# A change to a kernel

A Trainium2 kernel in raw Bass. Each change is traced through the code before it is run; then its result is given, and at the end why.

## The inputs

From the reference program:

~~~python
kernel_name = 'mk_adaln_d2_jaxref_r8_8c1278'
~~~

The reference program's inputs, by name, type and shape:

~~~text
L0_attn_x: float32 [8, 256, 128]
L0_attn_W_dkv: float32 [128, 32]
L0_attn_W_uk: float32 [32, 512]
L0_attn_W_uv: float32 [32, 512]
L0_attn_W_dq: float32 [128, 64]
L0_attn_W_uq: float32 [64, 512]
L0_attn_W_qr: float32 [64, 256]
L0_attn_W_kr: float32 [128, 32]
L0_attn_W_out: float32 [512, 128]
L0_attn_idx_wq: float32 [128, 256]
L0_attn_idx_wk: float32 [128, 64]
L0_attn_idx_w: float32 [4]
L0_attn_raw_delta: float32 [16]
L0_ffn_wqkv: float32 [2, 128, 1536]
L0_ffn_q_scale: float32 [2, 64]
L0_ffn_k_scale: float32 [2, 64]
L0_ffn_wo: float32 [2, 512, 128]
L0_ffn_ln_g: float32 [2, 128]
L0_ffn_ln_b: float32 [2, 128]
L0_ffn_w1: float32 [2, 128, 682]
L0_ffn_b1: float32 [2, 682]
L0_ffn_w2: float32 [2, 341, 128]
L0_ffn_b2: float32 [2, 128]
L0_c: float32 [8, 128]
L0_wmod: float32 [128, 768]
L1_attn_W_qkv: float32 [384, 128]
L1_attn_b_qkv: float32 [384]
L1_attn_W_out: float32 [128, 128]
L1_attn_b_out: float32 [128]
L1_ffn_gate_w: float32 [16, 128]
L1_ffn_expert_bias: float32 [16]
L1_ffn_w_gate: float32 [16, 128, 128]
L1_ffn_w_up: float32 [16, 128, 128]
L1_ffn_w_down: float32 [16, 128, 128]
L1_ffn_shared_gate_w: float32 [128, 128]
L1_ffn_shared_up_w: float32 [128, 128]
L1_ffn_shared_down_w: float32 [128, 128]
L1_c: float32 [8, 128]
L1_wmod: float32 [128, 768]
~~~

## The kernel

This version passes the check below. Parts that the changes do not touch are left out, as marked.

~~~python
import collections
import math
from contextlib import ExitStack
import numpy as np
import concourse.bass as bass
from concourse import mybir
F32 = mybir.dt.float32
BF16 = mybir.dt.bfloat16
U32 = mybir.dt.uint32
ALU = mybir.AluOpType
ACT = mybir.ActivationFunctionType
AX = mybir.AxisListType
P = 128
B, L, D = 8, 256, 128
NS = 2
ROUNDS = B // NS
NT = L // P
H, DH, DR, DC, DQ = 8, 64, 32, 32, 64
IH = 4
LW, RANKS = 64, 32
GT = L - LW
GP = 4
NG = GT // GP
GF = DC + 2 * DR
WIN = 64
HID = 341
HC = [128, 128, 85]
E1, TOPK = 16, 8
H1, D1, HR = 16, 8, 16
WMAX = 192
EXCLUDED, FORWARD, TAKEN = -3.0e38, -1.0e30, -3.4e38
MASKED = -1.0e30
SCALE_A = float(DH + DR) ** -0.5
SCALE_1 = 1.0 / math.sqrt(D1)
ROUTE = 2.826
PACKED = {"ident": (P,), "mask_i": (LW + RANKS + WMAX,), "source": (2,), "cT": (2, B), "w_kv": (DC + DR,),
# ... lines 37 to 39 left out
PACKED_LOADS = 2
LN_AND_EXP = "natural_log_exp_and_others"
LN_SHIFT = 65536.0
def shape_constants():
# ... lines 44 to 52 left out
    rank = np.arange(LW, LW + RANKS).astype(f)[None, :] * np.tile(theta, 2)[:, None]
# ... lines 54 to 86 left out
LAYER = [("Q0", 3.5), ("Q1", 4.0), ("Q2", 3.5), ("Q3", 4.0), ("Q4", 2.5),
         ("W0", 2.5), ("W1", 3.3), ("W2", 3.3), ("W3", 3.5), ("W4", 3.0), ("W5", 2.0), ("M0", 2.2)]
SLOTS = ([("F0", 1.2), ("N0a", 1.2), ("N0b", 2.0), ("F1", 3.5), ("F2", 2.2), ("F3", 2.5), ("F4", 2.8), ("F5", 2.8),
# ... lines 90 to 99 left out
LAG = 45.0
# ... lines 101 to 119 left out
        where[s] += us
        order.append((s, name))
    return order
GATHERED = ["gscore_mm", "gathT_mm"]
EXPERT_MM = ["e_gate", "e_gate", "e_up", "e_up"]
IN_ORDER = {
    "ln_mm": ["ln_center", "ln_var"] * 6,
    "ln_act": ["ln_squared", "ln_rstd"] * 6,
    "front_mm": ["x_turned", "a_proj", "kv_proj", "a_proj", "iscore_mm", "q2_mm", "ka_turned", "q2_mm", "q_turned", "q_turned"],
    "front_act": ["xT_copied", "a_copied", "kr_abs", "a_copied", "kr_log", "a_copied", "irel", "irel", "ka_copied",
                  "q2_log", "q_latent", "qa_copied", "qb_copied", "q2_log", "q_latent", "qa_copied", "qb_copied"],
    "front_dve": ["kvsrc_ready", "ka_ready", "isummed", "top_ready"],
    "gather_pe": (["gather_mm"] * 6 + GATHERED + ["gather_mm"] * 4 + GATHERED + ["gather_mm"] * 2 + GATHERED),
# ... lines 133 to 152 left out
GROUP = {name: group for group, names in IN_ORDER.items() for name in names}
ALONE = {"x_loaded": 16, "kv_split": 5, "q_ready": 2, "idx_saved": 32, "idx_spread": 16, "gsc_saved": 48, "gsc_back0": 64,
# ... lines 155 to 158 left out
    def __init__(self, sig, s):
        self.sig, self.s, self.r, self.sent = sig, s, 0, collections.Counter()
    def at(self, name, n, r=None):
        r = self.r if r is None else r
        if name in ALONE:
            return self.sig(f"{name}{self.s}"), ALONE[name] * r + n
        group = IN_ORDER[GROUP[name]]
        if n == 0:
            r, n = r - 1, group.count(name)
        places = [i + 1 for i, other in enumerate(group) if other == name]
        return self.sig(f"{GROUP[name]}{self.s}"), len(group) * r + places[n - 1]
    def one(self, name):
        if name in ALONE:
            return self.sig(f"{name}{self.s}"), 1
        group = IN_ORDER[GROUP[name]]
        assert group[self.sent[GROUP[name]] % len(group)] == name, name
        self.sent[GROUP[name]] += 1
        return self.sig(f"{GROUP[name]}{self.s}"), 1
class Steps:
    def __init__(self, eng, sem):
        self.eng, self.sem, self.n = eng, sem, 0
    def mark(self, ins):
        ins.then_inc(self.sem, 1)
        self.n += 1
        return self.n
    def wait(self, n=None):
        self.eng.wait_ge(self.sem, self.n if n is None else n)
    def link(self, ins):
        self.mark(ins)
        self.wait()
ARENA = 12320
class Views:
    def __init__(self, base):
        def part(first, n, rows=P):
            return base[0:rows, first:first + n]
        def three(first, a, n, rows=P):
            return part(first, a * n, rows).rearrange("p (a n) -> p a n", a=a)
        def four(first, a, c, n, rows=P):
            return part(first, a * c * n, rows).rearrange("p (a c n) -> p a c n", a=a, c=c)
# ... lines 198 to 251 left out
def program(nc, A, out, idx_scratch, score_scratch):
    ctx = ExitStack()
    with ctx:
        def sb(name, shape, dt=F32):
            return ctx.enter_context(nc.sbuf_tensor(name, shape, dt))
        sems = {}
        def sig(name):
            if name not in sems:
                sems[name] = ctx.enter_context(nc.semaphore(name))
            return sems[name]
        late_loads = []
        def weight(name, shape, to):
            t = sb("w_" + name, shape)
            to.append((t[tuple(slice(None) for _ in shape)], A[name]))
            return t
# ... lines 267 to 272 left out
        def packed(name):
            first = sum(width[n] for n in list(PACKED)[:list(PACKED).index(name)])
            view = all_packed[:, first:first + width[name]]
            axes = "abc"[:len(PACKED[name])]
            return view.rearrange(f"p ({' '.join(axes)}) -> p {' '.join(axes)}", **dict(zip(axes, PACKED[name])))
# ... lines 278 to 315 left out
        def staged(first, *widths):
            ends = np.cumsum([first, *widths]).tolist()
            return [arena[1][:, a:c] for a, c in zip(ends, ends[1:])]
# ... lines 319 to 339 left out
        mask_w_bf = sb("mask_w_bf", [P, P + WMAX], BF16)
        mean_mat = sb("mean_mat", [P, P])
        center_mat = sb("center_mat", [P, P])
        eps_col = sb("eps_col", [P, 1])
        one_col = sb("one_col", [P, 1])
        shift_col = sb("shift_col", [P, 1])
        modT = sb("modT", [P, 12, B])
# ... lines 347 to 361 left out
        ps = ctx.enter_context(nc.psum_tensor("ps", [P, 8, 512], F32))
        def cols(k):
            return slice(P * k, P * k + P)
        def keys(T):
            return P if T == 0 else WMAX
        def key_cols(T):
            return slice(0, P) if T == 0 else slice(LW, L)
        def bc(ap, axis, n):
            v = ap.unsqueeze(axis)
            shape = list(v.shape)
            shape[axis] = n
            return v.broadcast_to(shape)
        def banks(s):
            return [ps[:, 4 * s + i, :] for i in range(4)]
        def before_in_gather(s, r):
            return (1 - s, r) if s else ((1 - s, r - 1) if r else None)
        block = ctx.enter_context(nc.Block())
        def sync_stream(sp, s):
# ... lines 380 to 382 left out
            for r in range(ROUNDS):
                b = NS * r + s
                of.r = r
                for name, _ in SLOTS:
# ... lines 387 to 400 left out
                    if name in ("G3", "G5", "G7"):
                        n = ("G3", "G5", "G7").index(name)
                        sp.wait_ge(*at("gsc_ready", n + 1))
                        to = score_scratch[s, n, :].rearrange("(m q c) -> q m c", q=4, c=512)
                        sp.dma_start(to, m.gsc[:, n, :]).then_inc(sig(f"gsc_saved{s}"), 16)
                    if name in ("G4", "G6", "A0"):
                        n = ("G4", "G6", "A0").index(name)
# ... lines 408 to 414 left out
                    if name in ("A2", "A4"):
                        T = (0, 1)[name == "A4"]
                        sp.wait_ge(*at("u_prob", 2 * T + 2))
                        for n in ([0] if T == 0 else [1, 2]):
                            p0 = LW if n == 0 else LW * (n - 1)
# ... lines 420 to 431 left out
        def _(sp):
# ... lines 433 to 450 left out
            for s, name in slot_order():
                assert next(streams[s]) == name
            for s in range(NS):
                sp.wait_ge(sig(f"y_stored{s}"), 16 * ROUNDS)
        def tensor_stream(pe, s):
            m, bank = mem[s], banks(s)
            mm = pe.matmul
            of = Signals(sig, s)
            at, one = of.at, of.one
            def ln_center(n, src):
                mm(bank[1][:, 0:L], center_mat[:, :], src, start=True, stop=True).then_inc(*one("ln_center"))
            def ln_var(n):
                pe.wait_ge(*at("ln_squared", n + 1))
                mm(bank[2][:, 0:L], mean_mat[:, :], m.sq, start=True, stop=True).then_inc(*one("ln_var"))
            def gather(p):
                n = p // 2
                if p == 0:
                    pe.wait_ge(*at("kv_split", 5))
                    pe.wait_ge(*at("qa_copied", 2))
                    pe.wait_ge(*at("qb_copied", 2))
                else:
                    pe.wait_ge(*at("gath_evac", 2 * p))
                pe.wait_ge(*at("hot_ready", n + 1))
                for g in (2 * p, 2 * p + 1):
                    part = slice(512 * (g % 4), 512 * (g % 4) + 512)
                    terms = [(m.kv_part[i][:, 0, :], hot[n][:, part]) for i in range(3)]
                    if n == 2:
                        terms += [(m.kv_part[i][:, 1, :], hot[3][:, part]) for i in range(3)]
                    for i, (l_, r_) in enumerate(terms):
                        last = mm(bank[g % 2][0:GF, :], l_, r_, start=(i == 0), stop=(i == len(terms) - 1))
                    last.then_inc(*one("gather_mm"))
            def gathered_scores(n):
                pe.wait_ge(*at("gath_evac", 4 * n + 4))
                if n > 0:
                    pe.wait_ge(*at("gsc_ready", n))
                for blk in range(4):
                    for q in range(4):
                        t = 64 * n + 16 * q + 4 * blk
                        c0 = RANKS * (t - 64 * n)
                        last = mm(bank[2][32 * q:32 * q + 32, P * blk:P * blk + P],
                                  m.qbT[:, t:t + GP, :].rearrange("p t h -> p (t h)"),
                                  gath[:, n % 2, c0:c0 + P], start=True, stop=True)
                last.then_inc(*one("gscore_mm"))
                if n > 0:
                    pe.wait_ge(*at("gathT_ready", n))
                for j in range(16):
                    last = pe.transpose(bank[3][:, DC * j:DC * j + DC], gath[0:DC, n % 2, P * j:P * j + P], ident[0:DC, 0:DC])
                last.then_inc(*one("gathT_mm"))
            def att_scores(u):
                T, half = u // 2, u % 2
                n = keys(T)
                if u == 0:
                    pe.wait_ge(*at("gath_evac", 12))
                else:
                    pe.wait_ge(*at("u_bias", u))
# ... lines 506 to 510 left out
                last.then_inc(*one("u_mm"))
            def turn_probs(g, u, probs, tail):
                T = u // 2
                pe.wait_ge(*at("u_prob", 4 * g + u + 1))
                if u > 0:
                    pe.wait_ge(*at("u_pt_act", 4 * g + u))
                for h in range(4):
                    last = pe.transpose(bank[2][:, cols(h)], probs[:, h, 0:P], ident[:, :])
                last.then_inc(*one("u_turned"))
                if T == 1:
                    pe.wait_ge(*at("u_out", 4 * g + u))
                    for i in range(2):
                        last = pe.transpose(bank[3][:, 256 + P * i:256 + P * i + P], tail[:, cols(i)], ident[:, :])
                    last.then_inc(*one("u_turned"))
            def values_wait(g, u):
                pe.wait_ge(*at("u_pt_act", 4 * g + u + 1))
                if u > 0:
                    pe.wait_ge(*at("u_out", 4 * g + u))
                if u >= 2:
                    pe.wait_ge(*at("u_pt_dve", 2 * g + u - 1))
            def att_values(u):
                T, PT = u // 2, m.PTa[u % 2]
                values_wait(0, u)
                for h in range(4):
                    lat = m.kvsrc[:, 0, 0:DC] if T == 0 else m.ckv_b
                    last = mm(bank[3][32 * h:32 * h + 32, 0:P], lat, PT[:, cols(h)], start=True, stop=(T == 0))
                if T == 1:
                    for h in range(4):
                        rows_ = slice(64 * (h % 2), 64 * (h % 2) + 64)
                        last = mm(bank[3][32 * h:32 * h + 32, 0:P], m.ckv_c[rows_, :], PT[rows_, 512 + P * (h // 2):640 + P * (h // 2)],
                                  start=False, stop=True)
                last.then_inc(*one("u_pv"))
            def win_scores(l, u):
                T, half = u // 2, u % 2
                n = keys(T)
                if u > 0:
                    pe.wait_ge(*at("u_bias", 4 * l + u + 4))
                for i in range(2):
                    for j in range(2):
                        rows_ = slice(DH * j, DH * j + DH)
                        last = mm(bank[j][:, n * i:n * i + n], m.qT[rows_, 2 * half + i, cols(T)],
                                  m.kT[rows_, 2 * half + i, key_cols(T)], start=True, stop=True)
                last.then_inc(*one("u_mm"))
            def win_probs(u):
                n = keys(u // 2)
                return m.probs_w[u % 3][:, 0:4 * n].rearrange("p (h n) -> p h n", h=4)
# ... lines 557 to 572 left out
            def queries_keys(l, k):
                for j in range(2):
                    mm(bank[j], m.sh[:, cols(k)], wqkv[:, l, 512 * j:512 * j + 512], start=True, stop=True).then_inc(*one("qk_mm"))
            def values(l, c):
                if c < 2:
                    last = mm(bank[2 + c], m.sh[:, LW * c:LW * c + P], wqkv[:, l, 1024:], start=True, stop=True)
                else:
                    for j in range(2):
                        last = mm(bank[2][LW * j:LW * j + LW, :], m.sh[:, L - LW:], wqkv[:, l, 1024:], start=True, stop=True)
                last.then_inc(*one("v_mm"))
            def turn_queries(l, k, to):
                pe.wait_ge(*at("q_added", 2 * l + k + 1))
                for i in range(4):
                    last = pe.transpose(bank[to][:, cols(i)], m.own[k][:, cols(i)], ident[:, :])
                last.then_inc(*one("q_turn"))
            def turn_keys(l, k, to):
                pe.wait_ge(*at("k_ready", 2 * l + k + 1))
                for i in range(4):
                    last = pe.transpose(bank[to][:, cols(i)], m.own[k][:, 512 + P * i:640 + P * i], ident[:, :])
                last.then_inc(*one("k_turn"))
            def turn_q2(k):
                pe.wait_ge(*at("q_ready", k + 1))
                pe.wait_ge(*at("q_latent", k + 1))
                if k > 0:
                    pe.wait_ge(*at("qa_copied", k))
                    pe.wait_ge(*at("qb_copied", k))
                for i in range(4):
                    pe.transpose(bank[0][:, cols(i)], m.qa[:, 2 * i:2 * i + 2, :].rearrange("p h n -> p (h n)"), ident[:, :])
                for h in range(H):
                    last = pe.transpose(bank[1 + h // 4][0:GF, cols(h % 4)], m.qb[:, h, :], ident[:, :])
                last.then_inc(*one("q_turned"))
            def experts_of(i):
                return [0] if i == 0 else list(range(4 * i - 3, 4 * i + 1))
            def expert_gates(i):
                for j, e in enumerate(experts_of(i)):
                    last = mm(bank[j // 2][:, L * (j % 2):L * (j % 2) + L], experts[:, 0, e, :], m.hT, start=True, stop=True)
                    if j % 2 or i == 0:
                        last.then_inc(*one("e_gate"))
            def expert_ups(i):
                for j, e in enumerate(experts_of(i)):
                    to = bank[1] if i == 0 else bank[2 + j // 2]
                    last = mm(to[:, L * (j % 2):L * (j % 2) + L], experts[:, 1, e, :], m.hT, start=True, stop=True)
                    if j % 2 or i == 0:
                        last.then_inc(*one("e_up"))
            def expert_downs(i):
                pe.wait_ge(*at("e_hidden", 1 if i == 0 else 2 * i + 1))
                for j, e in enumerate(experts_of(i)):
                    for k in range(NT):
                        last = mm(bank[2 + j // 2][:, 256 * (j % 2) + P * k:256 * (j % 2) + P * k + P],
                                  m.moe_h[:, L * j + P * k:L * j + P * k + P], experts[:, 2, e, :], start=True, stop=True)
                    if j % 2 or i == 0:
                        last.then_inc(*one("e_down"))
            for r in range(ROUNDS):
# ... lines 626 to 628 left out
                if (r, s) == (0, 1):
                    pe.wait_ge(sig("absorbed"), 1)
                if r > 0:
                    pe.wait_ge(*at("e_silu", 0))
                for k in range(NT):
                    last = pe.transpose(bank[0][:, cols(k)], m.x_tok[:, k, :], ident[:, :])
                last.then_inc(*one("x_turned"))
                yield "F0"
                pe.wait_ge(*at("xT_copied", 1))
                ln_center(0, m.xT)
                yield "N0a"
                if r > 0:
                    pe.wait_ge(*at("e_sum", 0))
                ln_var(0)
                yield "N0b"
                pe.wait_ge(*at("ln_out", 1))
                mm(bank[0][:, 0:L], w_ki[:, :], m.hT, start=True, stop=True)
                mm(bank[0][:, L:], w_qi[:, 0:P], m.hT, start=True, stop=True).then_inc(*one("a_proj"))
                for k in range(NT):
# ... lines 648 to 654 left out
                mm(bank[3][:, 0:L], w_qi[:, P:], m.hT, start=True, stop=True)
                mm(bank[3][0:DQ, L:], w_dq[:, :], m.hT, start=True, stop=True).then_inc(*one("a_proj"))
                yield "F1"
                pe.wait_ge(*at("a_copied", 2))
                for T in range(2):
                    n, c0 = (LW, 0) if T == 0 else (WMAX, P)
                    for i in range(2):
# ... lines 662 to 668 left out
                if (r, s) == (0, 0):
                    pe.wait_ge(sig("absorbed"), 1)
                mm(bank[3], m.cqT[:, cols(0)], w_q2[:, :], start=True, stop=True).then_inc(*one("q2_mm"))
                yield "F3"
# ... lines 673 to 678 left out
                pe.wait_ge(*at("q2_log", 1))
                pe.wait_ge(*at("q_latent", 1))
                mm(bank[3], m.cqT[:, cols(1)], w_q2[:, :], start=True, stop=True).then_inc(*one("q2_mm"))
                yield "F6"
# ... lines 683 to 708 left out
                        turn_probs(0, u, m.probs_a[u // 2][:, 4 * (u % 2):4 * (u % 2) + 4, :], m.tail_a[u % 2])
                    yield f"A{i}"
                if r == 0:
                    pe.wait_ge(sig("absorbed"), 2)
                pe.wait_ge(*at("xg_loaded", 192))
                for n in range(3):
                    last = pe.transpose(bank[2][:, cols(n)], m.xg[:, n, :], ident[:, :])
# ... lines 716 to 718 left out
                    last = mm(bank[0][:, L:], w_vo4[:, i, :], m.oTa[:, i, :], start=(i == 0), stop=(i == 1))
                last.then_inc(*one("a_out"))
                yield "A6"
                pe.wait_ge(*at("pdiag_ready", 1))
                for j in range(NG):
                    q, jj = j % 4, j // 4
                    last = mm(bank[3][32 * q:32 * q + 32, 32 * jj:32 * jj + 32], m.gathT[:, j, :],
                              m.pdiag[:, j, :, :].rearrange("p t h -> p (t h)"), start=True, stop=True)
                last.then_inc(*one("og_mm"))
                yield "A7"
                pe.wait_ge(*at("og_ready", 1))
                pe.wait_ge(*at("a_added", 1))
                for h in range(H):
                    for q in range(4):
# ... lines 733 to 741 left out
                for l in range(2):
                    if r == 0 and l == 0:
                        pe.wait_ge(sig("late_loaded"), 16 * len(late_loads))
                    pe.wait_ge(*at("shifted", 4 * l + 2))
                    queries_keys(l, 0)
                    values(l, 0)
                    yield f"Q0.{l}"
# ... lines 749 to 766 left out
                    for i in range(6):
                        if i == 0:
                            pe.wait_ge(*at("q_copied", 2 * l + 2))
                            pe.wait_ge(*at("k_copied", 2 * l + 2))
                        if i < 4:
                            win_scores(l, i)
                        if i >= 2:
                            win_values(l, i - 2)
                        if 0 < i < 5:
                            turn_probs(1 + l, i - 1, win_probs(i - 1), m.tail_w[(i - 1) % 2])
                        yield f"W{i}.{l}"
                    pe.wait_ge(*at("u_out", 4 * l + 8))
                    for i in range(4):
                        last = mm(bank[0][:, 0:L], wo[:, l, i, :], m.oT[:, i, :], start=(i == 0), stop=(i == 3))
                    last.then_inc(*one("f_o"))
                    yield f"M0.{l}"
                    pe.wait_ge(*at("shifted", 4 * l + 4))
                    ln_center(2 + l, m.sh)
                    yield f"N{2 + l}a"
                    ln_var(2 + l)
                    yield f"N{2 + l}b"
                    pe.wait_ge(*at("ln_out", 3 + l))
                    for c in range(3):
                        n, c0 = HC[c], P * c
                        to = bank[0][:, L * c:L * c + L] if c < 2 else bank[1][0:n, 0:L]
                        last = mm(to, w1[:, l, HID + c0:HID + c0 + n], m.hT, start=True, stop=True)
                        if c > 0:
                            last.then_inc(*one("f_g"))
# ... lines 795 to 805 left out
                        last = mm(bank[0][:, 0:L], w2[0:n, l, c, :], m.hh[0:n, c, :], start=(c == 0), stop=(c == 2))
                    last.then_inc(*one("f_down"))
                    yield f"M2.{l}"
                pe.wait_ge(*at("x_updated", 2))
                ln_center(4, m.xT)
                yield "N4a"
                ln_var(4)
                yield "N4b"
                pe.wait_ge(*at("ln_out", 5))
                for w, to in ((w1q, bank[0]), (w1k, bank[2])):
                    for G in range(2):
                        last = mm(to[:, L * G:L * G + L], w[:, G, :], m.hT, start=True, stop=True)
                    last.then_inc(*one("x_proj"))
                for c in range(NT):
# ... lines 820 to 822 left out
                for v in range(4):
                    G, T = v // 2, v % 2
                    if v == 0:
                        pe.wait_ge(*at("x_k", 1))
                        pe.wait_ge(*at("x_v", 1))
                    else:
                        pe.wait_ge(*at("x_neg", v))
# ... lines 830 to 843 left out
                def values1(G):
                    pe.wait_ge(*at("st_exp", 8 * G + 8))
                    for c in range(2):
                        for j in range(2):
                            for e in range(4):
                                last = mm(bank[0][32 * e:32 * e + 32, 0:L],
                                          m.v_own[:, c, j, P * G + 32 * e:P * G + 32 * e + 32], m.PT1[2 * G + c][:, e, j, :],
                                          start=(c == 0 and j == 0), stop=(c == 1 and j == 1))
                    last.then_inc(*one("x_pv"))
                for v in range(4):
# ... lines 854 to 856 left out
                        yield "X8"
                        pe.wait_ge(*at("x_o", 1))
                    if v == 0:
                        pe.wait_ge(*at("x_aug", 1))
                    else:
                        pe.wait_ge(*at("st_exp", 4 * v))
                    for j in range(2):
# ... lines 864 to 868 left out
                    yield f"X{6 + v + v // 2}"
                values1(1)
                yield "X11"
                pe.wait_ge(*at("x_o", 2))
                mm(bank[1], sum_rows[:, :], m.o1, start=True, stop=True).then_inc(*one("x_sum"))
                yield "X12"
                pe.wait_ge(*at("x_on", 1))
                for G in range(2):
                    last = mm(bank[2][:, 0:L], w1o_rows[:, G, :], m.on1[:, L * G:L * G + L], start=(G == 0), stop=(G == 1))
                last.then_inc(*one("x_out"))
                yield "X13"
                pe.wait_ge(*at("x_updated", 3))
                ln_center(5, m.xT)
                yield "N5a"
                ln_var(5)
                yield "N5b"
                pe.wait_ge(*at("ln_out", 6))
                for k in range(NT):
                    mm(bank[3][:, E1 * k:E1 * k + E1], m.hT[:, cols(k)], gate_w[:, :], start=True, stop=True)
                for k in range(NT):
# ... lines 889 to 893 left out
                for i in range(1, 6):
# ... lines 895 to 897 left out
                    if i < 5:
                        if i == 1:
                            pe.wait_ge(*at("e_hidden", 1))
                        else:
                            pe.wait_ge(*at("e_silu", 2 * i - 1))
                        expert_gates(i)
                        pe.wait_ge(*at("e_sum", i))
# ... lines 905 to 933 left out
        def scalar_stream(act, st, s):
# ... lines 935 to 937 left out
            def copy(dst, src):
                return act.activation(dst, src, ACT.Copy)
            def ln_square(n):
                act.wait_ge(*at("ln_center", n + 1))
                act.activation(m.sq, bank[1][:, 0:L], ACT.Square).then_inc(*one("ln_squared"))
            def ln_rstd(n):
                act.wait_ge(*at("ln_var", n + 1))
                st.link(act.activation(m.rstd, bank[2][:, 0:L], ACT.Ln, bias=eps_col[:, :]))
                act.activation(m.rstd, m.rstd, ACT.Exp, scale=-0.5).then_inc(*one("ln_rstd"))
            def split_copy(i, src, n):
                if n > 0:
                    act.wait_ge(*at("kv_split", n))
                copy(m.kv_part[i], src).then_inc(*one("kv_split"))
            def query_parts(k):
# ... lines 952 to 956 left out
                else:
                    act.wait_ge(*at("q_ready", k))
                    act.wait_ge(*at("q_turned", k))
                st.link(act.activation(q_abs, raw, ACT.Abs))
# ... lines 961 to 964 left out
                copy(m.qa[:, :, 0:DC], lat)
                copy(m.qb[:, :, 0:DC], lat).then_inc(*one("q_latent"))
            def queries_out(k):
                act.wait_ge(*at("q_turned", k + 1))
                copy(m.qaT[:, :, cols(k)], bank[0].rearrange("p (i n) -> p i n", i=4)).then_inc(*one("qa_copied"))
                t0, t1, p0 = (0, LW, LW) if k == 0 else (LW, GT, 0)
                for i in range(2):
                    src = bank[1 + i][0:GF, :].rearrange("p (h t) -> p t h", h=4)[:, p0:P, :]
                    ins = copy(m.qbT[:, t0:t1, 4 * i:4 * i + 4], src)
                ins.then_inc(*one("qb_copied"))
            def gathered_out(n):
                act.wait_ge(*at("gscore_mm", n + 1))
                copy(m.gsc[:, n, :], bank[2]).then_inc(*one("gsc_ready"))
                act.wait_ge(*at("gathT_mm", n + 1))
                copy(m.gathT[:, 16 * n:16 * n + 16, :], bank[3].rearrange("p (j c) -> p j c", c=DC)).then_inc(*one("gathT_ready"))
            def turned_out(g, u, dst):
                act.wait_ge(*at("u_turned", 6 * g + (1, 2, 3, 5)[u]))
                if u >= 2:
                    act.wait_ge(*at("u_pv", 4 * g + u - 1))
                copy(dst[:, 0:512], bank[2]).then_inc(*one("u_pt_act"))
            def squares(l, k):
                for j in (1, 0):
                    if j == 1:
                        act.wait_ge(*at("qk_mm", 4 * l + 2 * k + 2))
                    else:
                        act.wait_ge(*at("qk_parts", 4 * l + 2 * k + 1))
                    act.activation(m.squares[k][:, 512 * j:512 * j + 512], bank[j], ACT.Square).then_inc(*one("qk_squared"))
            def values_out(l, c):
                act.wait_ge(*at("v_mm", 3 * l + c + 1))
                copy(m.v[:, c, :], bank[2 + c % 2]).then_inc(*one("v_copied"))
            def rescale(l, k):
                act.wait_ge(*at("ssq_ready", 2 * l + k + 1))
                st.link(act.activation(rs[s][:, k, :], ssq[s][:, k, :], ACT.Ln, scale=LN_SHIFT))
                act.activation(rs[s][:, k, :], rs[s][:, k, :], ACT.Exp, scale=-0.5, bias=shift_col[:, :]).then_inc(*one("rs_ready"))
            def queries_turned(l, k, at_):
                act.wait_ge(*at("q_turn", 2 * l + k + 1))
                copy(m.qT[:, :, cols(k)], bank[at_].rearrange("p (i n) -> p i n", i=4)).then_inc(*one("q_copied"))
            def keys_turned(l, k, at_):
                act.wait_ge(*at("k_turn", 2 * l + k + 1))
                copy(m.kT[:, :, cols(k)], bank[at_].rearrange("p (i n) -> p i n", i=4)).then_inc(*one("k_copied"))
            for r in range(ROUNDS):
# ... lines 1006 to 1184 left out
                act.wait_ge(*at("e_gate", 1))
                act.activation(m.moe_g[:, 0:L], bank[0][:, 0:L], ACT.Silu).then_inc(*one("e_silu"))
                act.preload_act_table_set(LN_AND_EXP)
                yield "E0"
                for i in range(1, 6):
# ... lines 1190 to 1200 left out
                    if i < 5:
                        for j in range(2):
                            act.wait_ge(*at("e_gate", 2 * i + j))
                            if j == 0:
                                act.wait_ge(*at("e_hidden", 2 * i - 1))
                            act.activation(m.moe_g[:, 512 * j:512 * j + 512], bank[j], ACT.Silu).then_inc(*one("e_silu"))
                        act.preload_act_table_set(LN_AND_EXP)
                    yield f"E{i}"
                yield "E6"
        @block.scalar
        def _(act):
# ... lines 1212 to 1222 left out
            act.wait_ge(sig("cols_set"), 4)
            streams = [scalar_stream(act, st, s) for s in range(NS)]
            order = slot_order()
            for i, (s, name) in enumerate(order):
                if i == order.index((0, "F1")):
                    act.wait_ge(sig("absorbed"), 1)
                    for j in range(4):
                        part = slice(32 * j, 32 * j + 32)
                        ins = act.activation(w_vo4[part, :, :], w_vo[part, j::4, :], ACT.Copy)
                    ins.then_inc(sig("absorbed"), 1)
                assert next(streams[s]) == name
        def vector_stream(dve, st, s):
            m, bank = mem[s], banks(s)
            of = Signals(sig, s)
            at, one = of.at, of.one
            def ln_scaled(n, dst, scale, bias):
                dve.wait_ge(*at("ln_rstd", n + 1))
                st.link(dve.tensor_tensor(dst, bank[1][:, 0:L], m.rstd, ALU.mult))
                dve.tensor_scalar(dst, dst, scale, bias, ALU.mult, ALU.add).then_inc(*one("ln_out"))
            def modulated(n, dst, c):
                ln_scaled(n, dst, modT[:, c, b:b + 1], modT[:, c - 1, b:b + 1])
            def shift():
                dve.tensor_copy(m.sh[0:64, :], m.fT[0:64, :]).then_inc(*one("shifted"))
                dve.tensor_copy(m.sh[64:P, 1:L], m.fT[64:P, 0:L - 1]).then_inc(*one("shifted"))
            def normed(g, u, probs, tail):
                dve.wait_ge(*at("u_exp", 4 * g + u + 1))
                st.link(dve.reciprocal(rl[s][:, u, :], ls[s][:, u, :]))
                part = probs[:, :, 0:P]
                ins = dve.tensor_tensor(part, part, bc(rl[s][:, u, :], 2, P), ALU.mult)
                if u >= 2:
                    ins = dve.tensor_tensor(tail.rearrange("p (h n) -> p h n", h=4), probs[:, :, P:WMAX],
                                            bc(rl[s][:, u, :], 2, WMAX - P), ALU.mult)
                if g == 0:
                    part = probs[:, :, keys(u // 2):]
                    ins = dve.tensor_tensor(part, part, bc(rl[s][:, u, :], 2, RANKS), ALU.mult)
                ins.then_inc(*one("u_prob"))
            def maxima(u, n, masked, mask, least):
                for h in range(4):
                    ins = dve.tensor_tensor_reduce(masked[:, h, 0:n], bank[h % 2][:, n * (h // 2):n * (h // 2) + n], mask,
                                                   1.0, least(h), ALU.add, ALU.max, mx[s][:, u, h:h + 1])
                st.link(ins)
            def turned_out(g, u, dst):
                dve.wait_ge(*at("u_turned", 6 * g + (0, 0, 4, 6)[u]))
                dve.wait_ge(*at("u_pv", 4 * g + u - 1))
                dve.tensor_copy(dst[:, 512:768], bank[3][:, 256:512]).then_inc(*one("u_pt_dve"))
# ... lines 1268 to 1280 left out
            def square_sums(l, k):
                dve.wait_ge(*at("qk_squared", 4 * l + 2 * k + 2))
                st.link(dve.tensor_reduce(ssq[s][:, k, :], m.squares[k].rearrange("p (h n) -> p h n", n=DH), AX.X, ALU.add))
                dve.tensor_scalar(ssq[s][:, k, :], ssq[s][:, k, :], 1e-24, None, ALU.max).then_inc(*one("ssq_ready"))
            def refined(l, k):
                dve.wait_ge(*at("rs_ready", 2 * l + k + 1))
                nt, g = newton[s], rs[s][:, k, :]
                st.link(dve.tensor_tensor(nt, ssq[s][:, k, :], g, ALU.mult))
                st.link(dve.scalar_tensor_tensor(nt, nt, -0.5, g, ALU.mult, ALU.mult))
                st.link(dve.scalar_tensor_tensor(g, nt, 1.5, g, ALU.add, ALU.mult))
                dve.tensor_scalar(cqs[s][:, k, :], g[:, 0:H], 8.0, None, ALU.mult).then_inc(*one("rs_final"))
# ... lines 1292 to 1309 left out
            for r in range(ROUNDS):
# ... lines 1311 to 1376 left out
                for p in range(6):
# ... lines 1378 to 1387 left out
                    for g in (2 * p, 2 * p + 1):
                        c0 = 512 * (g % 4)
                        dve.wait_ge(*at("gather_mm", g + 1))
                        dve.tensor_tensor(gath[:, g // 4 % 2, c0:c0 + 512].rearrange("p (t r) -> p t r", r=RANKS),
                                          bank[g % 2][0:GF, :].rearrange("p (t r) -> p t r", r=RANKS),
                                          bc(rank_tab[:, :], 1, 16), ALU.mult).then_inc(*one("gath_evac"))
                    yield f"G{p + 1}"
                yield "G7"
# ... lines 1396 to 1493 left out
                for v in range(4):
                    G, T = v // 2, v % 2
# ... lines 1496 to 1503 left out
                    to = m.mneg[:, T, G, :].rearrange("p (h n) -> p h n", n=HR)[:, :, D1]
                    dve.tensor_scalar(to, mx1[s][:, T, 8 * G:8 * G + 8], -1.0, None, ALU.mult).then_inc(*one("x_neg"))
                    yield f"X{v + 1}"
                dve.wait_ge(*at("m_turned", 1))
# ... lines 1508 to 1540 left out
                dve.scalar_tensor_tensor(comb, wgt, ROUTE, bc(rsm[s][:, 18:20], 2, E1), ALU.mult, ALU.mult)\
                   .then_inc(*one("comb_ready"))
                dve.wait_ge(*at("e_silu", 1))
                dve.wait_ge(*at("e_up", 1))
                dve.tensor_tensor(m.moe_h[:, 0:L], m.moe_g[:, 0:L], bank[1][:, 0:L], ALU.mult).then_inc(*one("e_hidden"))
                yield "E0"
                for i in range(1, 6):
                    expert_sum(i - 1)
                    if i < 5:
                        for j in range(2):
                            dve.wait_ge(*at("e_silu", 2 * i + j))
                            dve.wait_ge(*at("e_up", 2 * i + j))
                            dve.wait_ge(*at("e_down", 2 * i - 1))
# ... lines 1554 to 1558 left out
        def _(dve):
            st = Steps(dve, sig("dve_step"))
            dve.memset(mean_mat[:, :], 1.0 / P).then_inc(sig("cols_set"), 1)
            dve.memset(eps_col[:, :], 1e-5).then_inc(sig("cols_set"), 1)
            dve.memset(one_col[:, :], 1.0).then_inc(sig("cols_set"), 1)
# ... lines 1564 to 1573 left out
            dve.wait_ge(sig("cols_set"), 4)
            dve.tensor_tensor(center_mat[:, :], ident, mean_mat[:, :], ALU.subtract).then_inc(sig("centered"), 1)
            dve.wait_ge(sig("c_exp"), 1)
            st.link(dve.tensor_scalar(c_den[:, :, :], c_den[:, :, :], 1.0, None, ALU.add))
# ... lines 1578 to 1587 left out
            st.link(dve.tensor_tensor(gate, sign, size, ALU.mult))
            def absorbed():
                dve.wait_ge(sig("absorb_mm"), 1)
                dve.tensor_copy(w_q2[:, 0:H * DC], ps[0:DQ, 5, 0:H * DC])
                for i in range(2):
                    dve.tensor_copy(w_vo[:, 4 * i:4 * i + 4, :], ps[:, 6 + i, :].rearrange("p (h n) -> p h n", h=4))
                st.link(dve.tensor_tensor(b1out, ps[:, 5, 256:257], b1o[:, :], ALU.add))
                dve.tensor_scalar(b1mod[:, :], modT[:, 8, :], b1out, None, ALU.mult).then_inc(sig("absorbed"), 1)
            def rope_tables():
                dve.wait_ge(sig("table_loaded"), 16 * (len(table_loads) + len(table_rows)))
# ... lines 1598 to 1615 left out
            def other_tables():
                st.link(dve.tensor_scalar(rank_t, rank_a, dcol[:, 6:7], None, ALU.mult))
                st.link(dve.scalar_tensor_tensor(rank_tab[:, :], rank_b, dcol[:, 5:6], rank_t, ALU.mult, ALU.add))
                st.mark(dve.memset(rank_tab[0:DC, :], 1.0))
                st.mark(dve.tensor_copy(mask_a_bf[:, :], mask_a))
                st.mark(dve.tensor_copy(mask_w_bf[:, :], mask_w))
                for l in range(2):
                    for T in range(2):
                        ins = dve.tensor_tensor(xtab[:, l, T, :], xpos[:, T, :], qk_scale[:, l, :], ALU.mult)
                ins.then_inc(sig("tables_set"), 1)
                st.wait()
                dve.wait_ge(sig("tables_set"), 2)
# ... lines 1628 to 1637 left out
        def pool_stream(pool, st, s):
# ... lines 1639 to 1641 left out
            def rope(k):
# ... lines 1643 to 1648 left out
                for i, dsts in ((0, (m.qa[:, :, DC:],)), (1, (m.qb[:, :, DC:2 * DC], m.qb[:, :, 2 * DC:]))):
# ... lines 1650 to 1655 left out
                    if i == 0:
                        st.link(ins)
                ins.then_inc(*one("q_ready"))
            def added(l, k):
                for j in range(2):
                    own, turned = m.own[k][:, 512 * j:512 * j + 512], m.turned[k][:, 512 * j:512 * j + 512]
                    pool.wait_ge(*at("qk_parts", 4 * l + 2 * k + j + 1))
                    ins = pool.tensor_tensor(own, own, turned, ALU.add)
                    if j == 0:
                        ins.then_inc(*one("q_added"))
                    else:
                        st.mark(ins)
            def normed_keys(l, k):
                pool.wait_ge(*at("rs_final", 2 * l + k + 1))
                own = m.own[k][:, 512:].rearrange("p (h n) -> p h n", h=H)
                pool.tensor_tensor(own, own, bc(rs[s][:, k, H:], 2, DH), ALU.mult).then_inc(*one("k_ready"))
# ... lines 1672 to 1753 left out
        def _(pool):
            st = Steps(pool, sig("pool_step"))
            pool.wait_ge(sig("tables_set"), 1)
            streams = [pool_stream(pool, st, s) for s in range(NS)]
            for s, name in slot_order():
                assert next(streams[s]) == name
def lay_out(a):
# ... lines 1761 to 1772 left out
    o["uvT"] = np.tile(n["L0_attn_W_uv"].reshape(DC, H, DH).transpose(2, 1, 0), (1, 1, 4))
# ... lines 1774 to 1777 left out
    o["delta_col"] = np.tile(n["L0_attn_raw_delta"], GF // (DR // 2)).reshape(GF, 1)
# ... lines 1779 to 1811 left out
    both = [np.concatenate([n[f"L1_ffn_shared_{name}_w"][None], n["L1_ffn_w_" + name]], 0)
            for name in ("gate", "up", "down")]
# ... lines 1814 to 1816 left out
def kernel(**inputs):
# ... lines 1818 to 1821 left out
    A = {k: nc.dram_tensor("in_" + k, v.shape, mybir.dt.from_np(v.dtype), kind="ExternalInput").ap()
         for k, v in arrays.items()}
    out = nc.dram_tensor("out_x", (B, L, D), F32, kind="ExternalOutput").ap()
    idx = nc.dram_tensor("idx_scratch", (NS, GT * RANKS), BF16, kind="Internal").ap()
    scores = nc.dram_tensor("score_scratch", (NS, 3, P * 512), F32, kind="Internal").ap()
# ... lines 1827 to 1830 left out
~~~

## The check

Each version is built for the chip and then run in the instruction-level simulator with its race detector on. The run must end, and the outputs must be finite and agree with the reference within bounds. A version can fail by a data race, a semaphore race, a deadlock, NaN or inf, wrong values, a read of memory that it has not written, or a refusal by the build. The simulator fills memory that was never written with NaN and refuses most reads of bytes that still belong to an earlier tile. The race detector takes semaphore waits and drains, with what follows from them, as order. Queue order serves between TensorE's matmuls and transposes, except in the row-tile case below; on another engine it does not order a compute instruction's write after an earlier compute instruction's read, whatever the distance. It also counts as data races, when nothing orders them, two engines on one PSUM bank and 32-partition quadrant, reads included; two matmuls from different row tiles of one tiling mode into one bank and quadrant; and two Pool instructions in which different Q7 cores both read or both write the same 16 partitions, the cores being counted from each operand's start partition. A wait on an engine's compute instruction covers its earlier compute instructions. Most reads of SBUF or PSUM bytes last written under another tensor's name are refused, padding included.

## Change 1, to the kernel above

~~~diff
--- before.py
+++ after.py
@@ -120,6 +120,7 @@
         where[s] += us
         order.append((s, name))
     return order
+BUSY = ["1" * 400] * NS
 GATHERED = ["gscore_mm", "gathT_mm"]
 EXPERT_MM = ["e_gate", "e_gate", "e_up", "e_up"]
 IN_ORDER = {
@@ -340,6 +341,7 @@
         mask_w_bf = sb("mask_w_bf", [P, P + WMAX], BF16)
         mean_mat = sb("mean_mat", [P, P])
         center_mat = sb("center_mat", [P, P])
+        still = mean_mat[:, :].bitcast(BF16)
         eps_col = sb("eps_col", [P, 1])
         one_col = sb("one_col", [P, 1])
         shift_col = sb("shift_col", [P, 1])
@@ -457,9 +459,14 @@
             mm = pe.matmul
             of = Signals(sig, s)
             at, one = of.at, of.one
+            busy = iter(BUSY[s])
+            def keep_busy(to):
+                for _ in range(int(next(busy), 36)):
+                    mm(to, still[:, 0:P], still, start=True, stop=True)
             def ln_center(n, src):
                 mm(bank[1][:, 0:L], center_mat[:, :], src, start=True, stop=True).then_inc(*one("ln_center"))
             def ln_var(n):
+                keep_busy(bank[2][:, 0:L])
                 pe.wait_ge(*at("ln_squared", n + 1))
                 mm(bank[2][:, 0:L], mean_mat[:, :], m.sq, start=True, stop=True).then_inc(*one("ln_var"))
             def gather(p):
@@ -470,6 +477,8 @@
                     pe.wait_ge(*at("qb_copied", 2))
                 else:
                     pe.wait_ge(*at("gath_evac", 2 * p))
+                if p == 0:
+                    keep_busy(bank[0][:, 0:L])
                 pe.wait_ge(*at("hot_ready", n + 1))
                 for g in (2 * p, 2 * p + 1):
                     part = slice(512 * (g % 4), 512 * (g % 4) + 512)
@@ -480,9 +489,10 @@
                         last = mm(bank[g % 2][0:GF, :], l_, r_, start=(i == 0), stop=(i == len(terms) - 1))
                     last.then_inc(*one("gather_mm"))
             def gathered_scores(n):
-                pe.wait_ge(*at("gath_evac", 4 * n + 4))
                 if n > 0:
                     pe.wait_ge(*at("gsc_ready", n))
+                keep_busy(bank[2][:, 0:L])
+                pe.wait_ge(*at("gath_evac", 4 * n + 4))
                 for blk in range(4):
                     for q in range(4):
                         t = 64 * n + 16 * q + 4 * blk
@@ -511,9 +521,10 @@
                 last.then_inc(*one("u_mm"))
             def turn_probs(g, u, probs, tail):
                 T = u // 2
-                pe.wait_ge(*at("u_prob", 4 * g + u + 1))
                 if u > 0:
                     pe.wait_ge(*at("u_pt_act", 4 * g + u))
+                keep_busy(bank[2][:, 0:L])
+                pe.wait_ge(*at("u_prob", 4 * g + u + 1))
                 for h in range(4):
                     last = pe.transpose(bank[2][:, cols(h)], probs[:, h, 0:P], ident[:, :])
                 last.then_inc(*one("u_turned"))
@@ -523,11 +534,12 @@
                         last = pe.transpose(bank[3][:, 256 + P * i:256 + P * i + P], tail[:, cols(i)], ident[:, :])
                     last.then_inc(*one("u_turned"))
             def values_wait(g, u):
-                pe.wait_ge(*at("u_pt_act", 4 * g + u + 1))
                 if u > 0:
                     pe.wait_ge(*at("u_out", 4 * g + u))
                 if u >= 2:
                     pe.wait_ge(*at("u_pt_dve", 2 * g + u - 1))
+                keep_busy(bank[3][:, 0:L])
+                pe.wait_ge(*at("u_pt_act", 4 * g + u + 1))
             def att_values(u):
                 T, PT = u // 2, m.PTa[u % 2]
                 values_wait(0, u)
@@ -581,21 +593,24 @@
                         last = mm(bank[2][LW * j:LW * j + LW, :], m.sh[:, L - LW:], wqkv[:, l, 1024:], start=True, stop=True)
                 last.then_inc(*one("v_mm"))
             def turn_queries(l, k, to):
+                keep_busy(bank[to][:, 0:L])
                 pe.wait_ge(*at("q_added", 2 * l + k + 1))
                 for i in range(4):
                     last = pe.transpose(bank[to][:, cols(i)], m.own[k][:, cols(i)], ident[:, :])
                 last.then_inc(*one("q_turn"))
             def turn_keys(l, k, to):
+                keep_busy(bank[to][:, 0:L])
                 pe.wait_ge(*at("k_ready", 2 * l + k + 1))
                 for i in range(4):
                     last = pe.transpose(bank[to][:, cols(i)], m.own[k][:, 512 + P * i:640 + P * i], ident[:, :])
                 last.then_inc(*one("k_turn"))
             def turn_q2(k):
-                pe.wait_ge(*at("q_ready", k + 1))
-                pe.wait_ge(*at("q_latent", k + 1))
                 if k > 0:
                     pe.wait_ge(*at("qa_copied", k))
                     pe.wait_ge(*at("qb_copied", k))
+                keep_busy(bank[0][:, 0:L])
+                pe.wait_ge(*at("q_ready", k + 1))
+                pe.wait_ge(*at("q_latent", k + 1))
                 for i in range(4):
                     pe.transpose(bank[0][:, cols(i)], m.qa[:, 2 * i:2 * i + 2, :].rearrange("p h n -> p (h n)"), ident[:, :])
                 for h in range(H):
@@ -615,6 +630,11 @@
                     if j % 2 or i == 0:
                         last.then_inc(*one("e_up"))
             def expert_downs(i):
+                if i == 0:
+                    keep_busy(bank[2][:, 0:L])
+                else:
+                    pe.wait_ge(*at("e_silu", 2 * i + 1))
+                    keep_busy(bank[0][:, 0:L])
                 pe.wait_ge(*at("e_hidden", 1 if i == 0 else 2 * i + 1))
                 for j, e in enumerate(experts_of(i)):
                     for k in range(NT):
@@ -634,6 +654,7 @@
                     last = pe.transpose(bank[0][:, cols(k)], m.x_tok[:, k, :], ident[:, :])
                 last.then_inc(*one("x_turned"))
                 yield "F0"
+                keep_busy(bank[1][:, 0:L])
                 pe.wait_ge(*at("xT_copied", 1))
                 ln_center(0, m.xT)
                 yield "N0a"
@@ -641,6 +662,7 @@
                     pe.wait_ge(*at("e_sum", 0))
                 ln_var(0)
                 yield "N0b"
+                keep_busy(bank[0][:, 0:L])
                 pe.wait_ge(*at("ln_out", 1))
                 mm(bank[0][:, 0:L], w_ki[:, :], m.hT, start=True, stop=True)
                 mm(bank[0][:, L:], w_qi[:, 0:P], m.hT, start=True, stop=True).then_inc(*one("a_proj"))
@@ -655,6 +677,7 @@
                 mm(bank[3][:, 0:L], w_qi[:, P:], m.hT, start=True, stop=True)
                 mm(bank[3][0:DQ, L:], w_dq[:, :], m.hT, start=True, stop=True).then_inc(*one("a_proj"))
                 yield "F1"
+                keep_busy(bank[1][:, 0:L])
                 pe.wait_ge(*at("a_copied", 2))
                 for T in range(2):
                     n, c0 = (LW, 0) if T == 0 else (WMAX, P)
@@ -709,7 +732,8 @@
                         turn_probs(0, u, m.probs_a[u // 2][:, 4 * (u % 2):4 * (u % 2) + 4, :], m.tail_a[u % 2])
                     yield f"A{i}"
                 if r == 0:
-                    pe.wait_ge(sig("absorbed"), 2)
+                    pe.wait_ge(sig("w_vo4_set"), 1)
+                keep_busy(bank[2][:, 0:L])
                 pe.wait_ge(*at("xg_loaded", 192))
                 for n in range(3):
                     last = pe.transpose(bank[2][:, cols(n)], m.xg[:, n, :], ident[:, :])
@@ -719,6 +743,7 @@
                     last = mm(bank[0][:, L:], w_vo4[:, i, :], m.oTa[:, i, :], start=(i == 0), stop=(i == 1))
                 last.then_inc(*one("a_out"))
                 yield "A6"
+                keep_busy(bank[3][:, 0:L])
                 pe.wait_ge(*at("pdiag_ready", 1))
                 for j in range(NG):
                     q, jj = j % 4, j // 4
@@ -726,6 +751,7 @@
                               m.pdiag[:, j, :, :].rearrange("p t h -> p (t h)"), start=True, stop=True)
                 last.then_inc(*one("og_mm"))
                 yield "A7"
+                keep_busy(bank[1][:, 0:L])
                 pe.wait_ge(*at("og_ready", 1))
                 pe.wait_ge(*at("a_added", 1))
                 for h in range(H):
@@ -742,6 +768,8 @@
                 for l in range(2):
                     if r == 0 and l == 0:
                         pe.wait_ge(sig("late_loaded"), 16 * len(late_loads))
+                    if l == 0:
+                        keep_busy(bank[1][:, L:])
                     pe.wait_ge(*at("shifted", 4 * l + 2))
                     queries_keys(l, 0)
                     values(l, 0)
@@ -767,6 +795,7 @@
                     for i in range(6):
                         if i == 0:
                             pe.wait_ge(*at("q_copied", 2 * l + 2))
+                            keep_busy(bank[0][:, 0:L])
                             pe.wait_ge(*at("k_copied", 2 * l + 2))
                         if i < 4:
                             win_scores(l, i)
@@ -775,16 +804,19 @@
                         if 0 < i < 5:
                             turn_probs(1 + l, i - 1, win_probs(i - 1), m.tail_w[(i - 1) % 2])
                         yield f"W{i}.{l}"
+                    keep_busy(bank[1][:, 0:L])
                     pe.wait_ge(*at("u_out", 4 * l + 8))
                     for i in range(4):
                         last = mm(bank[0][:, 0:L], wo[:, l, i, :], m.oT[:, i, :], start=(i == 0), stop=(i == 3))
                     last.then_inc(*one("f_o"))
                     yield f"M0.{l}"
+                    keep_busy(bank[1][:, 0:L])
                     pe.wait_ge(*at("shifted", 4 * l + 4))
                     ln_center(2 + l, m.sh)
                     yield f"N{2 + l}a"
                     ln_var(2 + l)
                     yield f"N{2 + l}b"
+                    keep_busy(bank[3][:, 0:L])
                     pe.wait_ge(*at("ln_out", 3 + l))
                     for c in range(3):
                         n, c0 = HC[c], P * c
@@ -806,11 +838,13 @@
                         last = mm(bank[0][:, 0:L], w2[0:n, l, c, :], m.hh[0:n, c, :], start=(c == 0), stop=(c == 2))
                     last.then_inc(*one("f_down"))
                     yield f"M2.{l}"
+                keep_busy(bank[1][:, 0:L])
                 pe.wait_ge(*at("x_updated", 2))
                 ln_center(4, m.xT)
                 yield "N4a"
                 ln_var(4)
                 yield "N4b"
+                keep_busy(bank[0][:, 0:L])
                 pe.wait_ge(*at("ln_out", 5))
                 for w, to in ((w1q, bank[0]), (w1k, bank[2])):
                     for G in range(2):
@@ -823,6 +857,7 @@
                 for v in range(4):
                     G, T = v // 2, v % 2
                     if v == 0:
+                        keep_busy(bank[1][:, 0:L])
                         pe.wait_ge(*at("x_k", 1))
                         pe.wait_ge(*at("x_v", 1))
                     else:
@@ -857,6 +892,7 @@
                         yield "X8"
                         pe.wait_ge(*at("x_o", 1))
                     if v == 0:
+                        keep_busy(bank[1][:, 0:L])
                         pe.wait_ge(*at("x_aug", 1))
                     else:
                         pe.wait_ge(*at("st_exp", 4 * v))
@@ -869,19 +905,23 @@
                     yield f"X{6 + v + v // 2}"
                 values1(1)
                 yield "X11"
+                keep_busy(bank[1][:, 0:L])
                 pe.wait_ge(*at("x_o", 2))
                 mm(bank[1], sum_rows[:, :], m.o1, start=True, stop=True).then_inc(*one("x_sum"))
                 yield "X12"
+                keep_busy(bank[2][:, 0:L])
                 pe.wait_ge(*at("x_on", 1))
                 for G in range(2):
                     last = mm(bank[2][:, 0:L], w1o_rows[:, G, :], m.on1[:, L * G:L * G + L], start=(G == 0), stop=(G == 1))
                 last.then_inc(*one("x_out"))
                 yield "X13"
+                keep_busy(bank[1][:, 0:L])
                 pe.wait_ge(*at("x_updated", 3))
                 ln_center(5, m.xT)
                 yield "N5a"
                 ln_var(5)
                 yield "N5b"
+                keep_busy(bank[0][:, 0:L])
                 pe.wait_ge(*at("ln_out", 6))
                 for k in range(NT):
                     mm(bank[3][:, E1 * k:E1 * k + E1], m.hT[:, cols(k)], gate_w[:, :], start=True, stop=True)
@@ -1229,7 +1269,7 @@
                     for j in range(4):
                         part = slice(32 * j, 32 * j + 32)
                         ins = act.activation(w_vo4[part, :, :], w_vo[part, j::4, :], ACT.Copy)
-                    ins.then_inc(sig("absorbed"), 1)
+                    ins.then_inc(sig("w_vo4_set"), 1)
                 assert next(streams[s]) == name
         def vector_stream(dve, st, s):
             m, bank = mem[s], banks(s)
~~~

### Trace

1. The diff, in order.
   - `BUSY`: two strings of 400 "1".
   - `still`: a BF16 bitcast of `mean_mat`.
   - `keep_busy(to)`: a filler matmul into `to`.
   - Fillers in `ln_var` (bank 2), `gather` p=0 (bank 0), `gathered_scores` (bank 2), `turn_probs` (bank 2), `values_wait` (bank 3), `turn_queries`/`turn_keys` (bank `to`), `turn_q2` (bank 0) and `expert_downs` (bank 2 or 0, with an added `e_silu` wait). Several waits trade places.
   - Fillers in the main loop before `xT_copied`, `ln_out`, `a_copied`, `xg_loaded`, `pdiag_ready`, `og_ready`, `shifted` (`bank[1][:, L:]` for l=0), `k_copied`, `u_out`, `x_updated`, `x_k`, `x_aug`, `x_o` and `x_on`.
   - ACT's increment of `absorbed` becomes `w_vo4_set`, and PE's A6 wait follows it.

2. Operand shapes. `mean_mat` is [128,128] F32, so `still` is [128,256] BF16. The stationary part is [128,128], the moving part [128,256], and the output [128,256] F32, which is 1 KiB inside one bank. 1/128 is 0x3C000000, so the halves read as 0 and a finite bf16 value. The operands are legal and no NaN arises. Does `next(busy)` run out? Per round there are 6 in `ln_var`, 1+3 in the gather, 12 in `turn_probs`, about 12 in `values_wait` (`win_values` is left out), 8 in the turns, 2 in `turn_q2`, 5 in `expert_downs` and 23 in the loop. That is 72 a round and 288 over four rounds, below 400.

3. Is `mean_mat` written before the first filler, at N0a? DVE sets it with `cols_set`, and `centered` follows DVE's wait for `cols_set` 4. `center_mat` is read by PE soon after, but PE's wait for `centered` is not printed. It has to lie in lines 626 to 628 or 905 to 933. That line cannot be quoted, so no finding rests on it.

4. Semaphore split. DVE alone now increments `absorbed`, to 1. ACT waits for 1, copies `w_vo4`, then increments `w_vo4_set`. PE at A6 waits `w_vo4_set` >= 1. Printed waits on `absorbed` all ask for 1. No value 2 is asked for in the printed code, and ACT's wait carries DVE's writes along. This is sound.

5. Experts. `e_silu` counts 1 for i=0 and two each for i=1..4, so the last is 9. `expert_downs(1)` waits `e_silu` 3 and `expert_downs(4)` waits 9, each already a precondition of `e_hidden` 2i+1. No cycle forms. Bank 0 was read by the j=0 Silu, which the j=1 increment covers. The downs of i-1 must precede the `e_sum` i wait and therefore `expert_gates(i)`, so no new gate values are overwritten.

6. Round boundary. At F0 for r>0 PE waits `e_silu` 0, the previous round's 9th, which covers ACT's read of bank 1. The N0a filler into bank 1 then has no reader. `ln_var(0)` has `e_sum` 0 ahead of its bank 2 filler. After N0b the bank 0 filler follows `xT_copied` 1. These hold.

7. Gather. The p=0 filler comes after `qa_copied` 2 and `qb_copied` 2, so bank 0 is evacuated, partitions 96 to 127 included. `gathered_scores(n)` waits `gsc_ready` n first, and for n=0 bank 2 was released by `qb_copied` 2.

8. Probabilities. For u>0 `turn_probs` waits `u_pt_act` before the filler. For g=0, u=0 no printed wait stands between ACT's `copy(m.gsc[:, n, :], bank[2])` for n=2 and the bank 2 filler. The `u_prob` 1 wait that used to cover it now comes after. PE's lines 683 to 708 are left out and could hold a wait, so this is a possible second fault. `values_wait` for u=0 follows `turn_probs(g, 0)`, whose `u_prob` wait carries ACT's earlier reads. For u>=1 `u_out` precedes the filler, and for u>=2 `u_pt_dve` too.

9. M0 and after. By W5 PE holds `u_prob` for u=3, so the maxima reads of bank 1 are over. `ln_var(2+l)` finds bank 2 released by `u_pt_act` 4g+4. The bank 3 filler follows `u_out` 4l+8. Bank 0 before `ln_out` 5 follows `x_updated` 2.

10. Q0.0: `if l == 0: keep_busy(bank[1][:, L:])` and only then `pe.wait_ge(*at("shifted", 4 * l + 2))`. Why the right half? The LN group has six members, and n=0, 2, 3, 4, 5 are printed at PE; n=1 falls in the left-out lines 733 to 741, just before this loop. Its destination is printed in the helper: `mm(bank[1][:, 0:L], center_mat...)`. DVE's `ln_scaled(1, ...)` then waits `ln_rstd` 2 and runs `dve.tensor_tensor(dst, bank[1][:, 0:L], m.rstd, ALU.mult)`, whose result feeds `shift()` and `shifted` 2.

11. Timing by hand for s=0, r=0. PE issues `ln_center(1)` to ps bank 1, cols 0:256, then the bank 2 filler, the `ln_squared` 2 wait and `ln_var(1)`. ACT computes `rstd` and raises `ln_rstd`; DVE reads bank 1, cols 0:256, over 128 partitions. PE meanwhile reaches Q0.0. At r=0 it waits `late_loaded`, a load semaphore, and afterwards nothing from DVE. It writes bank 1, cols 256:512, in all four quadrants. Do disjoint columns help? The Trainium skill's PSUM page says that two engines in one bank and quadrant collide whatever the columns. ACT's Square read of bank 1 is covered by `ln_squared` 2; DVE's read would be covered by `ln_out` 2 or `shifted` 2, the latter awaited after the filler. In rounds 1 to 3 not even `late_loaded` stands there, and for s=1 the same pair occurs on ps bank 5.

12. Could a left-out line hold an `ln_out` 2 wait? The other LN sites put that wait at the consumer, after the `b` yield. Here the consumer takes `m.sh` and waits `shifted`, so none is due. Choosing `L:` also fits columns 0:L being still live.

13. Weighing. Counts, shapes, semaphores and the deadlock question close. The Q0.0 filler against DVE's read of bank 1 is unordered on every trip of l=0. The u=0 filler on bank 2 is a weaker second candidate, of the same kind. Values would come out unharmed in a plain simulation, because columns 0:256 are not overwritten, so the race detector is expected to report a PSUM bank conflict first.

Verdict before the run: it fails with a data race (chance of passing: 8 in 100).

### Result

The version failed with a data race.

~~~text
PsumBankConflict: PSUM bank conflict (core 0): DVE READ(ps) and the earlier PE WRITE(ps) both use PSUM bank 1, partitions 0-31, and nothing orders them: the earlier instruction is PE instruction #505 and engine DVE is only synchronized with PE instructions through #498.
Prior Instruction I-1057 :  PE Matmult wait:S[late_loaded]>=112 out=[dt.float32@ps_set+768:[[4096, 128], [1, 256]]] in=[dt.bfloat16@mean_mat_set:[[256, 128], [1, 256]], dt.bfloat16@mean_mat_set:[[256, 128], [1, 128]]] start_tensor_calc=True stop_tensor_calc=True tile_size=(128, 128) tile_position=(0, 0) 
Current Instruction I-11968 : DVE TensorTensor wait:S[ln_act0]>=4 out=[dt.float32@arena0_set+256:[[12320, 128], [1, 256]]] in=[dt.float32@ps_set+512:[[4096, 128], [1, 256]], dt.float32@arena0_set+1024:[[12320, 128], [1, 256]]] op=AluOpType.mult  update:S[dve_step]++1
~~~

## Trying a fix

Steps 10 and 11 found it. PE instruction #505 is the `late_loaded` filler at `ps` offset 768, bank 1. The DVE multiply reads offset 512 after `ln_act0` 4. A repair needs `ln_out` 2 before the filler; this keeps bank 1, while another bank would rest on left-out lines.

~~~diff
--- before.py
+++ after.py
@@ -770,4 +770,5 @@
                         pe.wait_ge(sig("late_loaded"), 16 * len(late_loads))
                     if l == 0:
+                        pe.wait_ge(*at("ln_out", 2))
                         keep_busy(bank[1][:, L:])
                     pe.wait_ge(*at("shifted", 4 * l + 2))
~~~

`ln_out` 2 is raised after DVE's multiply has read bank 1, and `shifted` 2 already depends on it, so no cycle or new count arises. The filler still precedes the `shifted` wait, in every round and both streams. Step 8's candidate lies earlier in PE order than #505 and drew no report, so it is left. The chief risk is a later filler, such as those in `turn_queries` and `turn_keys`, whose bank and waits rest on left-out lines. Chance of passing: 66 in 100.

The patched version passed the check.

The pass confirms that `ln_out` 2 before the filler orders DVE's read of `ps` bank 1; the patched version was not run on a chip. The patch cures the fault, keeping filler and bank. It gives up the filler's overlap with DVE's multiply and scaling. The forecast's "`shifted` 2 already depends on it" rests on the left-out call that fills `m.fT`. No printed line shows another place to mend.

## Why change 1 failed

The rule that decides comes from the check and from the Trainium skill's PSUM page: two engines in one bank and 32-partition quadrant conflict when nothing orders them, whatever the columns. Before the change, the printed PE writes to bank 1 that follow were those of `queries_keys(l, 0)`, after the `shifted` 2 wait.

On a chip, that page measured a TensorE write against a VectorE read at disjoint columns: overlap in time raises `PSUM_COLLISION`, and readers mostly get wrong data. This kernel on a chip: not run.

The trace in hindsight. Steps 10 and 11 decided it, with the exact pair, the bank and the right missing wait; the message confirms them.

Step 5 is false in "must precede the `e_sum` i wait and therefore `expert_gates(i)`": the printed code calls `expert_gates(i)` before `pe.wait_ge(*at("e_sum", i))`. The place of `expert_downs` in that loop is left out.

The sum in step 2 is right: 72 a round, 288 in four rounds. It takes some calls from left-out lines, such as the one in `win_values`, as given.

Step 8's possible second fault, the bank 2 filler at g=0, u=0, also stands in the patched version, which passed, so that doubt is settled; the line that closes it is not printed. The `centered` doubt of step 3 is settled likewise. Steps 2, 3, 5, 8, 10, 11 and 12 touched on left-out lines.

To carry over. When filler matmuls are put ahead of a wait, list for the target bank every other engine's read or write that this wait used to cover and no earlier wait does, by bank and 32-partition quadrant; free columns in the same bank do not make the write safe.
